# A change to a kernel

A Trainium2 kernel in Tile for eight cores. Each change is traced through the code before it is run; then its result is given, and at the end why.

## The inputs

From the reference program:

~~~python
kernel_name = 'mk_decoder_postln_d1_seqx_r4_542f23'
~~~

The reference program's inputs, by name, type and shape, before any split over the cores:

~~~text
x: bfloat16 [8, 512, 256]
ctx_1024: bfloat16 [8, 512, 256]
L0_attn_Wqkv: bfloat16 [256, 768]
L0_attn_Wout: bfloat16 [256, 256]
L0_xattn_w_q: bfloat16 [256, 256]
L0_xattn_b_q: bfloat16 [256]
L0_xattn_w_k: bfloat16 [256, 256]
L0_xattn_b_k: bfloat16 [256]
L0_xattn_w_v: bfloat16 [256, 256]
L0_xattn_b_v: bfloat16 [256]
L0_xattn_w_o: bfloat16 [256, 256]
L0_xattn_b_o: bfloat16 [256]
L0_ffn_gate_w: bfloat16 [8, 256]
L0_ffn_we_gate: bfloat16 [8, 256, 256]
L0_ffn_we_up: bfloat16 [8, 256, 256]
L0_ffn_we_down: bfloat16 [8, 256, 256]
L0_ffn_ws_gate: bfloat16 [512, 256]
L0_ffn_ws_up: bfloat16 [512, 256]
L0_ffn_ws_down: bfloat16 [256, 512]
~~~

## The kernel

This version passes the check below.

~~~python
import numpy as np
import ml_dtypes
import concourse.bass as bass
from concourse import mybir
BF = mybir.dt.bfloat16
F32 = mybir.dt.float32
U32 = mybir.dt.uint32
ALU = mybir.AluOpType
ACTF = mybir.ActivationFunctionType
AX = mybir.AxisListType
T = 512
D = 256
H = 16
HD = 16
E = 8
LIMIT = 60.0
CAP = 1280
NB = 4
EPS = 1e-5
def input_shard_spec():
    s = ("core_a", "core_b", "hbm")
    return {
        "x": (s, None, None),
        "ctx_1024": (s, None, None),
        "L0_ffn_we_gate": (s, None, None),
        "L0_ffn_we_up": (s, None, None),
        "L0_ffn_we_down": (s, None, None),
    }
def _consts():
    bf = ml_dtypes.bfloat16
    inv_freq = 1.0 / 10000.0 ** (np.arange(0, HD, 2, dtype=np.float32) / HD)
    freqs = np.arange(T, dtype=np.float32)[:, None] * inv_freq[None, :]
    emb = np.concatenate([freqs, freqs], -1)
    cos = np.tile(np.cos(emb).T, (8, 1))
    sin = np.tile(np.sin(emb).T, (8, 1))
    p = np.arange(128)
    hm = (p[:, None] // HD == np.arange(8)[None, :])
    ident = np.eye(128)
    upper = (p[:, None] < p[None, :])
    mask = np.repeat(hm[:, :, None], 128, 2).reshape(128, 1024)
    cb = np.concatenate([ident, upper, np.ones((128, 128)), hm, cos, sin, mask], 1).astype(bf)
    iota = np.tile(np.arange(8, dtype=np.float32), (128, 1))
    cf = np.concatenate([np.eye(128), iota, hm], 1).astype(np.float32)
    r = np.arange(8)
    prior = np.tile((r[None, :] < r[:, None]).astype(np.float32)[:, None, :], (1, 128, 1))
    return cb, cf, prior
class K:
    pass
def load_all(k, tc, ins):
    nc = tc.nc
    cb, cf, prior = _consts()
    k.cb_d = nc.inline_tensor(cb, name="cst_bf")
    k.cf_d = nc.inline_tensor(cf, name="cst_f32")
    k.prior_d = nc.inline_tensor(prior, name="cst_prior")
    p = k.pers
    k.x = p.tile([128, 4, D], BF, name="x")
    k.ctx = p.tile([128, 4, D], BF, name="ctx")
    k.ci = p.tile([128, 392], BF, name="ci")
    k.cs = p.tile([128, 1024], BF, name="cs")
    k.mask = p.tile([128, 8, 128], BF, name="mask")
    k.cf = p.tile([128, 144], F32, name="cf")
    k.prior = p.tile([128, 8], F32, name="prior")
    k.wk_ = p.tile([128, 2, D], BF, name="wk_")
    k.wq_ = p.tile([128, 2, D], BF, name="wq_")
    k.wv_ = p.tile([128, 2, D], BF, name="wv_")
    k.wout = p.tile([128, 2, D], BF, name="wout")
    k.xw = p.tile([128, 4, 2, D], BF, name="xw")
    k.bq = p.tile([128, 2], BF, name="bq")
    k.bvo = p.tile([1, 2, D], BF, name="bvo")
    k.gw = p.tile([8, D], BF, name="gw")
    k.wn = p.tile([128, 3, 2, D], BF, name="wn")
    k.wsn = p.tile([128, 2, 4, D], BF, name="wsn")
    k.wsd = p.tile([128, 2, 2, D], BF, name="wsd")
    k.ident, k.upper, k.ones, k.hmb = k.ci[:, 0:128], k.ci[:, 128:256], k.ci[:, 256:384], k.ci[:, 384:392]
    k.cos, k.sin = k.cs[:, 0:512], k.cs[:, 512:1024]
    k.identf, k.iota8, k.hm = k.cf[:, 0:128], k.cf[:, 128:136], k.cf[:, 136:144]
    r2 = lambda a: a.rearrange("(n p) d -> p n d", p=128)
    W = ins["L0_attn_Wqkv"]
    nc.scalar.dma_start(out=k.ci[:], in_=k.cb_d[:, 0:392])
    nc.sync.dma_start(out=k.x[:], in_=r2(ins["x"][0]))
    nc.scalar.dma_start(out=k.wk_[:], in_=r2(W[:, 256:512]))
    nc.sync.dma_start(out=k.wq_[:], in_=r2(W[:, 0:256]))
    nc.scalar.dma_start(out=k.cs[:], in_=k.cb_d[:, 392:1416])
    nc.sync.dma_start(out=k.mask[:], in_=k.cb_d[:, 1416:2440].rearrange("p (h t) -> p h t", h=8))
    nc.scalar.dma_start(out=k.wv_[:], in_=r2(W[:, 512:768]))
    for i, n in enumerate(("gate", "up", "down")):
        nc.sync.dma_start(out=k.wn[:, i], in_=r2(ins["L0_ffn_we_" + n][0]))
    nc.sync.dma_start(out=k.wout[:], in_=r2(ins["L0_attn_Wout"]))
    nc.sync.dma_start(out=k.cf[:], in_=k.cf_d[:, :])
    nc.sync.dma_start(out=k.ctx[:], in_=r2(ins["ctx_1024"][0]))
    for i, n in enumerate(("q", "k", "v", "o")):
        nc.sync.dma_start(out=k.xw[:, i], in_=r2(ins["L0_xattn_w_" + n]))
    with nc.allow_non_contiguous_dma(reason="small bias column load"):
        nc.sync.dma_start(out=k.bq[:], in_=ins["L0_xattn_b_q"].rearrange("(n p) -> p n", p=128))
    nc.sync.dma_start(out=k.bvo[:, 0], in_=ins["L0_xattn_b_v"].rearrange("(o d) -> o d", o=1))
    nc.sync.dma_start(out=k.bvo[:, 1], in_=ins["L0_xattn_b_o"].rearrange("(o d) -> o d", o=1))
    nc.sync.dma_start(out=k.gw[:], in_=ins["L0_ffn_gate_w"][:, :])
    for i, n in enumerate(("gate", "up")):
        nc.sync.dma_start(out=k.wsn[:, i], in_=r2(ins["L0_ffn_ws_" + n]))
    nc.sync.dma_start(out=k.wsd[:], in_=ins["L0_ffn_ws_down"][:, :].rearrange("(n p) (c i) -> p n c i", p=128, c=2))
    pid = nc.sync.partition_id()
    nc.sync.dma_start(out=k.prior[:], in_=k.prior_d[bass.ds(pid, 1), :, :].rearrange("o p r -> p (o r)"))
def transpose_to(k, nc, dst, srcs, evac):
    ps = k.pm.tile([128, len(srcs), 128], BF, name="tp", tag="m")
    for i, s in enumerate(srcs):
        nc.tensor.transpose(ps[:, i], s, k.ident)
    evac(dst, ps[:])
def input_T(k, tc, dst, src, evs):
    nc = tc.nc
    for d in range(2):
        transpose_to(k, nc, dst[:, d].rearrange("p (n t) -> p n t", t=128),
                     [src[:, n, d * 128:(d + 1) * 128] for n in range(4)], evs[d])
def rotated(k, tc, w, name, eng):
    r = k.pers.tile([128, 2, D], BF, name=name)
    sv = w[:].rearrange("p n (i two) -> p n i two", two=2)
    dv = r[:].rearrange("p n (i two) -> p n i two", two=2)
    eng.tensor_scalar(dv[:, :, :, 0], sv[:, :, :, 1], -1.0, 1.0, ALU.mult, ALU.mult)
    eng.tensor_copy(dv[:, :, :, 1], sv[:, :, :, 0])
    return r
def self_k(k, tc, t):
    nc = tc.nc
    c = slice(t * 128, (t + 1) * 128)
    ps = k.pm.tile([128, T], F32, name="qp", tag="m")
    pr = k.pm.tile([128, T], F32, name="qr", tag="m")
    for d in range(2):
        nc.tensor.matmul(ps[:], lhsT=k.wk_[:, d, c], rhs=k.xT[:, d], start=(d == 0), stop=(d == 1))
    for d in range(2):
        nc.tensor.matmul(pr[:], lhsT=k.wkr[:, d, c], rhs=k.xT[:, d], start=(d == 0), stop=(d == 1))
    a = k.wk.tile([128, T], BF, name="ra")
    b = k.wk.tile([128, T], BF, name="rb")
    nc.vector.tensor_tensor(a[:], ps[:], k.cos, ALU.mult)
    nc.vector.tensor_tensor(b[:], pr[:], k.sin, ALU.mult)
    nc.vector.tensor_tensor(k.sK[:, t], a[:], b[:], ALU.add)
def mask_q(k, tc, q, qm, engs):
    for t in range(2):
        if engs[t] is tc.nc.vector:
            engs[t].tensor_tensor(qm[:, t], q[:, t].unsqueeze(1).to_broadcast([128, 8, 128]), k.mask[:], ALU.mult)
        else:
            for h in range(8):
                engs[t].tensor_scalar(qm[:, t, h], q[:, t], k.hm[:, h:h + 1], 1.0, ALU.mult, ALU.mult)
def self_q(k, tc, b, engs=None):
    nc = tc.nc
    tok = slice(b * 128, (b + 1) * 128)
    ps = k.pm.tile([128, 2, 2, 128], F32, name="sq", tag="m")
    for i, w in enumerate((k.wq_, k.wqr)):
        for t in range(2):
            for d in range(2):
                nc.tensor.matmul(ps[:, i, t], lhsT=w[:, d, t * 128:(t + 1) * 128], rhs=k.xT[:, d, tok], start=(d == 0), stop=(d == 1))
    a = k.wk.tile([128, 2, 128], BF, name="qa")
    c = k.wk.tile([128, 2, 128], BF, name="qb")
    nc.vector.tensor_tensor(a[:], ps[:, 0], k.cos[:, tok].unsqueeze(1).to_broadcast([128, 2, 128]), ALU.mult)
    nc.vector.tensor_tensor(c[:], ps[:, 1], k.sin[:, tok].unsqueeze(1).to_broadcast([128, 2, 128]), ALU.mult)
    q = k.qp.tile([128, 2, 128], BF, name="q")
    nc.vector.tensor_tensor(q[:], a[:], c[:], ALU.add)
    qm = k.qp.tile([128, 2, 8, 128], BF, name="qm")
    mask_q(k, tc, q, qm, engs or (nc.vector, nc.gpsimd))
    return q, qm
def vproj_half(k, tc, va, half, srcT, w, bias, ev):
    nc = tc.nc
    ps = k.pm.tile([128, 2, D], F32, name="vps", tag="m")
    for j in range(2):
        n = half * 2 + j
        for d in range(2):
            nc.tensor.matmul(ps[:, j], lhsT=srcT[:, d, n * 128:(n + 1) * 128], rhs=w(d), start=(d == 0), stop=(d == 1 and bias is None))
        if bias is not None:
            nc.tensor.matmul(ps[:, j], lhsT=k.ones[0:1, :], rhs=bias, start=False, stop=True)
    ev(va[:, half * 2:half * 2 + 2, :, 0:HD], ps[:].rearrange("p j (h c) -> p j h c", c=HD))
def cross_w(k, tc, i, ev):
    transpose_to(k, tc.nc, k.xwT[:, i].rearrange("p a (b c) -> p (a b) c", c=128),
                 [k.xw[:, i, b, a * 128:(a + 1) * 128] for a in range(2) for b in range(2)], ev)
def cross_k(k, tc, t, ev):
    nc = tc.nc
    ps = k.pm.tile([128, T], F32, name="xk", tag="m")
    for d in range(2):
        nc.tensor.matmul(ps[:], lhsT=k.xwT[:, 1, d, t * 128:(t + 1) * 128], rhs=k.cT[:, d], start=(d == 0), stop=(d == 1))
    ev(k.xK[:, t], ps[:])
def cross_q(k, tc, x1T, engs=None):
    nc = tc.nc
    ps = k.pm.tile([128, 2, 128], F32, name="xq", tag="m")
    for t in range(2):
        for d in range(2):
            nc.tensor.matmul(ps[:, t], lhsT=k.xwT[:, 0, d, t * 128:(t + 1) * 128], rhs=x1T[:, d], start=(d == 0), stop=(d == 1))
    q = k.qp.tile([128, 2, 128], BF, name="xq_")
    nc.vector.tensor_tensor(q[:], ps[:], k.bqf[:].unsqueeze(2).to_broadcast([128, 2, 128]), ALU.add)
    qm = k.qp.tile([128, 2, 8, 128], BF, name="xqm", bufs=4)
    mask_q(k, tc, q, qm, engs or (nc.vector, nc.gpsimd))
    return q, qm
def gate_w(k, tc):
    nc = tc.nc
    ps = k.pm.tile([128, 2, 8], BF, name="gps", tag="m")
    for d in range(2):
        nc.tensor.transpose(ps[:, d], k.gw[:, d * 128:(d + 1) * 128], k.ident[0:8, 0:8])
    nc.vector.tensor_copy(k.gwT[:], ps[:])
def shared_w(k, tc, e, m):
    nc = tc.nc
    blk = (lambda a, b: k.wsn[:, m, e * 2 + b, a * 128:(a + 1) * 128]) if m < 2 else (
        lambda a, b: k.wsd[:, b, e, a * 128:(a + 1) * 128])
    ev = nc.vector.tensor_copy if m < 2 else (lambda o, i: nc.vector.tensor_scalar(o, i, 0.5, None, ALU.mult))
    transpose_to(k, nc, k.wsT[:, e, m].rearrange("p a (b c) -> p (a b) c", c=128),
                 [blk(a, b) for a in range(2) for b in range(2)], ev)
def weight(k, e, m, a):
    if e >= 8:
        return k.wsT[:, e - 8, m, a]
    o = (m * 2 + a) * D
    return k.wT[:, e, o:o + D]
def norms(k, tc, src, n, dst):
    nc = tc.nc
    sq = k.wk.tile([128, 2, n * 128], BF, name=f"nsq{n}")
    nc.gpsimd.tensor_tensor(sq[:], src, src, ALU.mult)
    yield 0.0, 4
    ps = k.pm.tile([128, 16, n], F32, name="nps", tag="m")
    for t in range(2):
        for j in range(n):
            nc.tensor.matmul(ps[:, t * 8:(t + 1) * 8, j], lhsT=sq[:, t, j * 128:(j + 1) * 128], rhs=k.hmb, start=True, stop=True)
    nc.vector.tensor_reduce(dst, ps[:], AX.X, ALU.max)
    yield 0.05 * n, 0
def bound(k, tc):
    nc = tc.nc
    nq = k.sm.tile([128, 2, 2, 16], F32, name="nq")
    nc.vector.tensor_reduce(nq[:, 0], k.nq[:].rearrange("p f b h -> p f h b"), AX.X, ALU.max)
    nc.vector.tensor_copy(nq[:, 1], k.nk[:])
    yield 0.0, 1
    ps = k.pm.tile([32, 2, 128], F32, name="bps", tag="m")
    for i in range(2):
        nc.tensor.transpose(ps[:, i], nq[:, i].rearrange("p f h -> p (f h)"), k.identf)
    mx = k.sm.tile([32, 2], F32, name="bmx")
    nc.vector.tensor_reduce(mx[:], ps[:], AX.X, ALU.max)
    pr = k.sm.tile([32, 1], F32, name="bpr")
    nc.vector.tensor_tensor(pr[:], mx[:, 0:1], mx[:, 1:2], ALU.mult)
    nc.vector.tensor_scalar(k.safe[:], pr[:], (4.0 * LIMIT) ** 2, None, ALU.is_le)
    yield 0.3, 0
class Phase:
    def __init__(self, k, tc, Km, VA, q):
        self.k, self.tc, self.Km, self.VA, self.q = k, tc, Km, VA, q
        self.s, self.pt, self.pv = {}, {}, {}
    def qk(self, b, u):
        k, nc = self.k, self.tc.nc
        t, g, kp = u // 4, u // 2 % 2, u % 2
        s = k.ps.tile([128, 2, 4, 128], F32, name="s", tag="s")
        for j in range(2):
            kt = kp * 2 + j
            nc.tensor.matmul(s[:, j].rearrange("p h q -> p (h q)"), lhsT=self.Km[:, t, kt * 128:(kt + 1) * 128],
                             rhs=self.q[b][:, t, g * 4:g * 4 + 4].rearrange("p h q -> p (h q)"), start=True, stop=True)
        self.s[b, u] = s
    def exp(self, b, u):
        k, nc = self.k, self.tc.nc
        pt = k.pp.tile([128, 2, 4, 128], BF, name="pt")
        nc.scalar.activation(pt[:], self.s.pop((b, u))[:], ACTF.Exp, scale=0.25)
        self.pt[b, u] = pt
    def av(self, b, u):
        k, nc = self.k, self.tc.nc
        if u == 1:
            self.pv[b] = k.pv.tile([128, H, HD + 1], F32, name="pv", tag="pv")
        pts = [self.pt.pop((b, u - 1)), self.pt.pop((b, u))]
        for hh in range(4):
            h = u // 2 * 4 + hh
            for kt in range(4):
                nc.tensor.matmul(self.pv[b][:, h], lhsT=pts[kt // 2][:, kt % 2, hh], rhs=self.VA[:, kt, h],
                                 start=(kt == 0), stop=(kt == 3))
def normalise(k, tc, pv):
    nc = tc.nc
    rc = k.sm.tile([128, H], F32, name="rc")
    nc.vector.reciprocal(rc[:], pv[:, :, HD])
    att = k.wk.tile([128, D], BF, name="att")
    nc.vector.tensor_tensor(att[:].rearrange("p (h c) -> p h c", c=HD), pv[:, :, 0:HD],
                            rc[:].unsqueeze(2).to_broadcast([128, H, HD]), ALU.mult)
    return att
def safe_attention(k, tc, qm, Km, VA):
    nc = tc.nc
    pv = k.pv.tile([128, H, HD + 1], F32, name="pv", tag="pv")
    for h in range(H):
        s = k.pm.tile([128, T], F32, name="fs", tag="m")
        nc.tensor.matmul(s[:], lhsT=qm[:, h // 8, h % 8], rhs=Km[:, h // 8], start=True, stop=True)
        mx = k.sm.tile([128, 1], F32, name="fmx")
        nc.vector.tensor_reduce(mx[:], s[:], AX.X, ALU.max)
        nc.vector.tensor_scalar(mx[:], mx[:], -0.25, None, ALU.mult)
        pr = k.wk.tile([128, 4, 128], BF, name="fp")
        nc.scalar.activation(pr[:].rearrange("p n t -> p (n t)"), s[:], ACTF.Exp, bias=mx[:], scale=0.25)
        pt = k.wk.tile([128, 4, 128], BF, name="fpt")
        transpose_to(k, nc, pt[:], [pr[:, n] for n in range(4)], nc.vector.tensor_copy)
        for kt in range(4):
            nc.tensor.matmul(pv[:, h], lhsT=pt[:, kt], rhs=VA[:, kt, h], start=(kt == 0), stop=(kt == 3))
    return normalise(k, tc, pv)
def layernorm(k, tc, h, out):
    nc = tc.nc
    st = k.sm.tile([128, 6], F32, name="st")
    mv = k.sm.tile([128, 2], F32, name="mv")
    nc.vector.bn_stats(st[:], h)
    nc.vector.bn_aggr(mv[:], st[:])
    ve = k.sm.tile([128, 1], F32, name="ve")
    nc.vector.tensor_scalar(ve[:], mv[:, 1:2], EPS, None, ALU.add)
    rs = k.sm.tile([128, 1], F32, name="rs")
    nc.gpsimd.tensor_tensor(rs[:], ve[:], k.mhalf[:], ALU.pow)
    yield 0.0, 2
    nc.vector.tensor_scalar(out, h, mv[:, 0:1], rs[:], ALU.subtract, ALU.mult)
def post_attn(k, tc, att, w, resid, bias, x1):
    nc = tc.nc
    aT = k.wk.tile([128, 2, 128], BF, name="aT")
    ps = k.pm.tile([128, 2, 128], BF, name="atp", tag="m")
    for d in range(2):
        nc.tensor.transpose(ps[:, d], att[:, d * 128:(d + 1) * 128], k.ident)
    nc.vector.tensor_copy(aT[:], ps[:])
    yield 0.15, 1
    po = k.pm.tile([128, D], F32, name="po", tag="m")
    h = k.wk.tile([128, D], F32, name="hres")
    if bias is not None:
        nc.tensor.matmul(po[:], lhsT=k.ones[0:1, :], rhs=bias, start=True, stop=False)
    for d in range(2):
        nc.tensor.matmul(po[:], lhsT=aT[:, d], rhs=w(d), start=(d == 0 and bias is None), stop=(d == 1))
    nc.vector.tensor_tensor(h[:], po[:], resid, ALU.add)
    yield 0.3, 0
    yield from layernorm(k, tc, h[:], x1)
def transpose_f32(k, tc, x1, dsts):
    nc = tc.nc
    ps = k.pm.tile([128, 2, 128], F32, name="xtp", tag="m")
    for d in range(2):
        nc.tensor.transpose(ps[:, d], x1[:, d * 128:(d + 1) * 128], k.identf)
    for o in dsts:
        nc.vector.tensor_copy(o, ps[:])
def route(k, tc, b, x2Tf):
    nc = tc.nc
    lp = k.pm.tile([128, 8], F32, name="lp", tag="m")
    for d in range(2):
        nc.tensor.matmul(lp[:], lhsT=x2Tf[:, d], rhs=k.gwT[:, d], start=(d == 0), stop=(d == 1))
    lg = k.sm.tile([128, 8], F32, name="lg")
    nc.vector.tensor_copy(lg[:], lp[:])
    mx = k.sm.tile([128, 8], F32, name="mx")
    ix = k.sm.tile([128, 8], U32, name="ix")
    nc.vector.max(mx[:], lg[:])
    nc.vector.max_index(ix[:], mx[:], lg[:])
    ixf = k.sm.tile([128, 2], F32, name="ixf")
    nc.vector.tensor_copy(ixf[:], ix[:, 0:2])
    oh = k.sm.tile([128, 2, 8], F32, name="oh")
    nc.vector.tensor_tensor(oh[:], k.iota8.unsqueeze(1).to_broadcast([128, 2, 8]), ixf[:].unsqueeze(2).to_broadcast([128, 2, 8]), ALU.is_equal)
    nc.vector.tensor_tensor(k.sel[:, b], oh[:, 0], oh[:, 1], ALU.add)
    ex = k.sm.tile([128, 8], F32, name="ex")
    nc.vector.tensor_scalar(ex[:], mx[:], mx[:, 0:1], None, ALU.subtract)
    z = k.sm.tile([128, 1], F32, name="z")
    nc.scalar.activation(ex[:], ex[:], ACTF.Exp, accum_out=z[:])
    yield 0.1, 1
    den = k.sm.tile([128, 1], F32, name="den")
    nc.vector.scalar_tensor_tensor(den[:], z[:], 1e-20, ex[:, 1:2], ALU.mult, ALU.add)
    nc.vector.tensor_tensor(den[:], den[:], ex[:, 0:1], ALU.add)
    nc.vector.reciprocal(den[:], den[:])
    w = k.sm.tile([128, 2], F32, name="w")
    nc.vector.tensor_scalar(w[:], ex[:, 0:2], den[:], 0.5, ALU.mult, ALU.mult)
    w1 = k.sm.tile([128, 8], F32, name="w1")
    nc.vector.tensor_scalar(w1[:], oh[:, 1], w[:, 1:2], None, ALU.mult)
    nc.vector.scalar_tensor_tensor(k.wts[:, b], oh[:, 0], w[:, 0:1], w1[:], ALU.mult, ALU.add)
def count_send(k, tc, cc, every, sem):
    nc = tc.nc
    cp = k.pm.tile([128, 9], F32, name="cp", tag="m")
    for m in range(4):
        nc.tensor.matmul(cp[:, 0:8], lhsT=k.ones, rhs=k.sel[:, m], start=(m == 0), stop=(m == 3))
    nc.tensor.matmul(cp[:, 8:9], lhsT=k.ones[0:32, :], rhs=k.safe[:], start=True, stop=True)
    cnt = k.sm.tile([128, 9], F32, name="cnt")
    nc.vector.tensor_copy(cnt[:], cp[:])
    inc = cc.remote_dma_broadcast_einops(every[:], cnt[:], remote_sem=sem, repeat="R p f -> S p R f")
    cc.wait_inc(sem, inc, acquire=[every[:]])
def local_pos(k, tc):
    nc = tc.nc
    cl = k.pm.tile([128, 4, 8], F32, name="cl", tag="m")
    for n in range(4):
        for m in range(n + 1):
            nc.tensor.matmul(cl[:, n], lhsT=k.upper if m == n else k.ones, rhs=k.sel[:, m], start=(m == 0), stop=(m == n))
    loc = k.sm.tile([128, 4, 8], F32, name="loc")
    nc.vector.tensor_copy(loc[:], cl[:])
    return loc
def capacity(k, tc, every, loc, comb):
    nc = tc.nc
    m = k.sm.tile([128, 8, 8], F32, name="cm")
    nc.vector.tensor_tensor(m[:], every[:, :, 0:8], k.prior[:].unsqueeze(2).to_broadcast([128, 8, 8]), ALU.mult)
    off = k.sm.tile([128, 8], F32, name="off")
    nc.vector.tensor_reduce(off[:], m[:].rearrange("p r e -> p e r"), AX.X, ALU.add)
    pos = k.sm.tile([128, 4, 8], F32, name="pos")
    nc.vector.tensor_tensor(pos[:], loc[:], off[:].unsqueeze(1).to_broadcast([128, 4, 8]), ALU.add)
    nc.vector.scalar_tensor_tensor(comb[:], pos[:], float(CAP), k.wts[:], ALU.is_lt, ALU.mult)
PAIRS = ((8, 9), (0, 1), (2, 3), (4, 5), (6, 7))
def moe(k, tc, x2T, x2, y0, eo, tail=False):
    nc = tc.nc
    for n, pr in enumerate(PAIRS):
        act = k.ap.tile([128, 2, 2, 128], BF, name="act")
        g = k.pm.tile([128, 2, 2, 128], F32, name="g", tag="m")
        u = k.pm.tile([128, 2, 2, 128], F32, name="u", tag="m")
        s = k.wk.tile([128, 2, 2, 128], F32, name="sil")
        s2 = k.wk.tile([128, 2, 2, 128], BF, name="sil2")
        f = lambda a: a.rearrange("p j i t -> p (j i t)")
        for m, ps in ((0, g), (1, u)):
            for j, e in enumerate(pr):
                for it in range(2):
                    for d in range(2):
                        nc.tensor.matmul(ps[:, j, it], lhsT=weight(k, e, m, d)[:, it * 128:(it + 1) * 128], rhs=x2T[:, d], start=(d == 0), stop=(d == 1))
            if m == 0:
                nc.scalar.activation(f(s[:]), f(g[:]), ACTF.Tanh, scale=0.5)
                yield 0.53, 0
        nc.vector.scalar_tensor_tensor(f(s2[:]), f(s[:]), 1.0, f(g[:]), ALU.add, ALU.mult)
        if n in POOL_MOE:
            us = k.wk.tile([128, 2, 2, 128], BF, name="us")
            nc.scalar.copy(f(us[:]), f(u[:]))
            nc.gpsimd.tensor_tensor(f(act[:]), f(us[:]), f(s2[:]), ALU.mult)
        else:
            nc.vector.tensor_tensor(f(act[:]), f(u[:]), f(s2[:]), ALU.mult)
        yield 0.53, 2
        if n == 0:
            y = k.pm.tile([128, D], F32, name="y", tag="m")
            for j in range(2):
                for it in range(2):
                    nc.tensor.matmul(y[:], lhsT=act[:, j, it], rhs=weight(k, 8 + j, 2, it), start=(j == 0 and it == 0), stop=(j == 1 and it == 1))
            nc.vector.tensor_tensor(y0, y[:], x2, ALU.add)
        else:
            y = k.pm.tile([128, 2, D], F32, name="ye", tag="m")
            for j in range(2):
                for it in range(2):
                    nc.tensor.matmul(y[:, j], lhsT=act[:, j, it], rhs=weight(k, pr[j], 2, it), start=(it == 0), stop=(it == 1))
            (nc.scalar.copy if n % 2 else nc.vector.tensor_copy)(eo[:, pr[0]:pr[0] + 2], y[:])
        yield 0.5, 0
def combine(k, tc, b, comb, eo, y0, out):
    nc = tc.nc
    dg = k.wk.tile([128, 8, 128], BF, name="dg")
    for e in range(8):
        if e % 2:
            nc.vector.tensor_scalar(dg[:, e], k.ident, comb[:, b, e:e + 1], None, ALU.mult)
        else:
            nc.scalar.activation(dg[:, e], k.ident, ACTF.Copy, scale=comb[:, b, e:e + 1])
    y = k.pv.tile([128, D], F32, name="yc", tag="pv")
    for e in range(8):
        nc.tensor.matmul(y[:], lhsT=dg[:, e], rhs=eo[:, e], start=(e == 0), stop=(e == 7))
    h = k.wk.tile([128, D], F32, name="hres")
    nc.vector.tensor_tensor(h[:], y[:], y0, ALU.add)
    yield 1.0, 0
    yield from layernorm(k, tc, h[:], out)
def drain(*gens):
    gens = list(gens)
    while gens:
        gens = [g for g in gens if next(g, None) is not None]
def output(k, tc, cc, out, b, mine, dst, sem):
    nc = tc.nc
    inc = cc.remote_dma_broadcast_einops(dst[:], mine[:], remote_sem=sem, repeat="R p f -> S p R f")
    cc.wait_inc(sem, inc, acquire=[dst[:]])
    nc.sync.dma_start(out=out[:, b * 128:(b + 1) * 128].rearrange("r p d -> p r d"), in_=dst[:])
class Fillers:
    def __init__(self):
        self.step, self.urgent, self.queue, self.credit = 0, [], [], 0.0
    def add(self, gen, urgent=False, delay=0):
        (self.urgent if urgent else self.queue).append([self.step + delay, gen])
    def tick(self, budget, live=2):
        self.credit = min(self.credit + budget, 1.2)
        for item in list(self.urgent):
            while item[0] <= self.step:
                r = next(item[1], None)
                if r is None:
                    self.urgent.remove(item)
                    break
                self.credit -= r[0]
                item[0] = self.step + r[1]
        progress = True
        while self.credit > 0 and progress and self.queue:
            progress = False
            for item in self.queue[:live]:
                if item[0] <= self.step:
                    r = next(item[1], None)
                    progress = True
                    if r is None:
                        self.queue.remove(item)
                    else:
                        self.credit -= r[0]
                        item[0] = self.step + r[1]
                    break
        self.step += 1
    @property
    def busy(self):
        return bool(self.urgent or self.queue)
def simple(pe, *fs):
    def gen():
        for f in fs:
            f()
            yield pe, 0
    return gen()
POOL_MOE = (1, 3)
def kernel(tc, ins, outs):
    nc = tc.nc
    out = outs[0]
    k = K()
    ET = mybir.EngineType
    from contextlib import ExitStack
    with ExitStack() as es:
        k.pers = es.enter_context(tc.sbuf_pool(name="pers", bufs=1))
        k.wk = es.enter_context(tc.sbuf_pool(name="wk", bufs=2))
        k.qp = es.enter_context(tc.sbuf_pool(name="qp", bufs=2))
        k.ap = es.enter_context(tc.sbuf_pool(name="ap", bufs=3))
        k.sm = es.enter_context(tc.sbuf_pool(name="sm", bufs=2))
        k.pp = es.enter_context(tc.sbuf_pool(name="pp", bufs=5))
        k.ps = es.enter_context(tc.psum_pool(name="ps", bufs=2))
        k.pm = es.enter_context(tc.psum_pool(name="pm", bufs=3))
        k.pv = es.enter_context(tc.psum_pool(name="pvp", bufs=1))
        p = k.pers
        cast = nc.vector.tensor_copy
        k.mhalf = p.tile([128, 1], F32, name="mhalf")
        k.sel = p.tile([128, 4, 8], BF, name="sel")
        k.wts = p.tile([128, 4, 8], F32, name="wts")
        k.nq = p.tile([128, 2, 4, 16], F32, name="nq")
        k.nk = p.tile([128, 2, 16], F32, name="nk")
        k.safe = p.tile([32, 1], BF, name="safe")
        k.xT = p.tile([128, 2, T], BF, name="xT")
        k.cT = p.tile([128, 2, T], BF, name="cT")
        k.sK = p.tile([128, 2, T], BF, name="sK")
        k.xK = p.tile([128, 2, T], BF, name="xK")
        k.sV = p.tile([128, 4, H, HD + 1], BF, name="sV")
        k.xV = p.tile([128, 4, H, HD + 1], BF, name="xV")
        k.xwT = p.tile([128, 4, 2, D], BF, name="xwT")
        k.bqf = p.tile([128, 2], F32, name="bqf")
        k.gwT = p.tile([128, 2, 8], F32, name="gwT")
        k.wsT = p.tile([128, 2, 3, 2, D], BF, name="wsT")
        k.wTm = p.tile([128, 3, 2, D], BF, name="wTm")
        k.wT = p.tile([128, 8, 3 * 2 * D], BF, name="wT")
        x1 = p.tile([128, 4, D], F32, name="x1")
        x2 = p.tile([128, 4, D], F32, name="x2")
        y0 = p.tile([128, 4, D], F32, name="y0")
        x2T = p.tile([128, 4, 2, 128], BF, name="x2T")
        eo = p.tile([128, 4, 8, D], BF, name="eo")
        every = p.tile([128, 8, 9], F32, name="everycnt")
        comb = p.tile([128, 4, 8], F32, name="comb")
        mine = p.tile([128, 4, D], BF, name="mine")
        dst = [p.tile([128, 8, D], BF, name=f"every{b}") for b in range(NB)]
        unsafe = p.tile([128, 1], mybir.dt.int32, name="unsafe")
        def expert_w():
            for m in range(3):
                transpose_to(k, nc, k.wTm[:, m].rearrange("p a (b c) -> p (a b) c", c=128),
                             [k.wn[:, m, b, a * 128:(a + 1) * 128] for a in range(2) for b in range(2)], cast)
                if m < 2:
                    yield 0.3, 0
            with tc.collective(replica_groups=[list(range(8))], shared_outs=[k.wT[:]], sems=1) as cc:
                (recv,) = cc.sems
                inc = cc.remote_dma_broadcast_einops(k.wT[:], k.wTm[:].rearrange("p m a d -> p (m a d)"), remote_sem=recv, repeat="R p f -> S p R f")
                cc.wait_inc(recv, inc, acquire=[k.wT[:]])
            yield 0.3, 0
        F = Fillers()
        load_all(k, tc, ins)
        nc.gpsimd.memset(k.mhalf[:], -0.5)
        nc.gpsimd.memset(k.sV[:, :, :, HD:HD + 1], 1.0)
        nc.gpsimd.memset(k.xV[:, :, :, HD:HD + 1], 1.0)
        es2 = es.enter_context(ExitStack())
        es2.enter_context(tc.manual_schedule(engines={ET.PE, ET.Activation, ET.DVE, ET.Pool}))
        k.wqr = rotated(k, tc, k.wq_, "wqr", nc.gpsimd)
        k.wkr = rotated(k, tc, k.wk_, "wkr", nc.vector)
        input_T(k, tc, k.xT, k.x, (nc.scalar.copy, cast))
        self_k(k, tc, 0)
        sq, xq = {}, {}
        sqm, xqm = {}, {}
        sq[0], sqm[0] = self_q(k, tc, 0, (nc.vector, nc.gpsimd))
        A = Phase(k, tc, k.sK, k.sV, sqm)
        X = Phase(k, tc, k.xK, k.xV, xqm)
        wv = lambda d: k.wv_[:, d]
        xwv = lambda d: k.xwT[:, 2, d]
        def q_next(b):
            sq[b], sqm[b] = self_q(k, tc, b)
            yield 0.6, 0
            yield from norms(k, tc, sq[b][:], 1, k.nq[:, 0, b])
        def end_self(b, att):
            yield from post_attn(k, tc, att, lambda d: k.wout[:, d], k.x[:, b], None, x1[:, b])
            yield 0, 1
            x1T = k.wk.tile([128, 2, 128], BF, name="x1T")
            transpose_f32(k, tc, x1[:, b], [x1T[:]])
            yield 0.3, 1
            xq[b], xqm[b] = cross_q(k, tc, x1T)
            yield 0.3, 0
            yield from norms(k, tc, xq[b][:], 1, k.nq[:, 1, b])
        def end_cross(b, att):
            yield from post_attn(k, tc, att, lambda d: k.xwT[:, 3, d], x1[:, b], k.bvo[0:1, 1], x2[:, b])
            yield 0, 1
            x2Tf = k.wk.tile([128, 2, 128], F32, name="x2Tf")
            transpose_f32(k, tc, x2[:, b], [x2Tf[:], x2T[:, b]])
            F.add(moe(k, tc, x2T[:, b], x2[:, b], y0[:, b], eo[:, b]), delay=1)
            yield 0.3, 1
            yield from route(k, tc, b, x2Tf)
        F.add(norms(k, tc, sq[0][:], 1, k.nq[:, 0, 0]), delay=3)
        F.add(expert_w(), delay=2)
        F.add(norms(k, tc, k.sK[:], 4, k.nk[:, 0]), delay=4)
        F.add(simple(0.3, lambda: input_T(k, tc, k.cT, k.ctx, (cast, cast))))
        F.add(simple(0.3, lambda: cross_w(k, tc, 0, cast), lambda: cast(k.bqf[:], k.bq[:]), lambda: cross_w(k, tc, 1, cast)))
        F.add(simple(0.5, lambda: cross_k(k, tc, 0, cast), lambda: cross_k(k, tc, 1, cast)))
        F.add(simple(0.3, lambda: cross_w(k, tc, 2, cast), lambda: cross_w(k, tc, 3, cast)))
        F.add(norms(k, tc, k.xK[:], 4, k.nk[:, 1]))
        F.add(simple(0.6, *[lambda h=h: vproj_half(k, tc, k.xV, h, k.cT, xwv, k.bvo[0:1, 0], cast) for h in range(2)]))
        F.add(simple(0.1, lambda: gate_w(k, tc)))
        F.add(simple(0.3, *[lambda e=e, m=m: shared_w(k, tc, e, m) for e in range(2) for m in range(3)]))
        units = [(ph, b, u) for ph in (A, X) for b in range(NB) for u in range(8)]
        units[0][0].qk(0, 0)
        units[1][0].qk(0, 1)
        self_k(k, tc, 1)
        for h in range(2):
            vproj_half(k, tc, k.sV, h, k.xT, wv, None, cast)
        for i, (ph, b, u) in enumerate(units):
            ph.exp(b, u)
            if i + 2 < len(units):
                units[i + 2][0].qk(*units[i + 2][1:])
            if u % 2:
                ph.av(b, u)
            if ph is A and u == 1 and b + 1 < NB:
                F.add(q_next(b + 1), urgent=True)
            if u == 7:
                att = normalise(k, tc, ph.pv.pop(b))
                F.add((end_self if ph is A else end_cross)(b, att), urgent=True, delay=1)
            F.tick(0.3 if ph is A else 0.8)
            if i == 40:
                F.add(bound(k, tc))
        if True:
            oc = es2.enter_context(tc.collective(replica_groups=[list(range(8))], shared_outs=[every[:]] + [d[:] for d in dst], sems=5))
            while F.urgent:
                F.tick(0.8)
            count_send(k, tc, oc, every, oc.sems[0])
            loc = local_pos(k, tc)
            while F.busy:
                F.tick(3.0, live=3)
            capacity(k, tc, every, loc, comb)
            gens = [combine(k, tc, b, comb, eo[:, b], y0[:, b], mine[:, b]) for b in range(NB)]
            for b in range(NB):
                drain(gens[b])
                output(k, tc, oc, out, b, mine[:, b], dst[b], oc.sems[1 + b])
            es2.close()
~~~

## The check

Each version is built for the chip and then run in the instruction-level simulator with its race detector on. The run must end, and the outputs must be finite and agree with the reference within bounds. A version can fail by a data race, a semaphore race, a deadlock, NaN or inf, wrong values, a read of memory that it has not written, or a refusal by the build. The simulator fills memory that was never written with NaN and refuses most reads of bytes that still belong to an earlier tile. Tile gives a tile its slot at its first write; tiles of one tag take their slots in the order in which the code first writes them, while other ready work may be reordered; a deadlock over slots is found when the kernel is built.

## Change 1, to the kernel above

~~~diff
--- before.py
+++ after.py
@@ -76,17 +76,17 @@
     k.identf, k.iota8, k.hm = k.cf[:, 0:128], k.cf[:, 128:136], k.cf[:, 136:144]
     r2 = lambda a: a.rearrange("(n p) d -> p n d", p=128)
     W = ins["L0_attn_Wqkv"]
-    nc.scalar.dma_start(out=k.ci[:], in_=k.cb_d[:, 0:392])
     nc.sync.dma_start(out=k.x[:], in_=r2(ins["x"][0]))
-    nc.scalar.dma_start(out=k.wk_[:], in_=r2(W[:, 256:512]))
+    nc.sync.dma_start(out=k.ci[:], in_=k.cb_d[:, 0:392])
     nc.sync.dma_start(out=k.wq_[:], in_=r2(W[:, 0:256]))
-    nc.scalar.dma_start(out=k.cs[:], in_=k.cb_d[:, 392:1416])
+    nc.sync.dma_start(out=k.wk_[:], in_=r2(W[:, 256:512]))
+    nc.sync.dma_start(out=k.cs[:], in_=k.cb_d[:, 392:1416])
     nc.sync.dma_start(out=k.mask[:], in_=k.cb_d[:, 1416:2440].rearrange("p (h t) -> p h t", h=8))
-    nc.scalar.dma_start(out=k.wv_[:], in_=r2(W[:, 512:768]))
+    nc.sync.dma_start(out=k.cf[:], in_=k.cf_d[:, :])
+    nc.sync.dma_start(out=k.wv_[:], in_=r2(W[:, 512:768]))
     for i, n in enumerate(("gate", "up", "down")):
         nc.sync.dma_start(out=k.wn[:, i], in_=r2(ins["L0_ffn_we_" + n][0]))
     nc.sync.dma_start(out=k.wout[:], in_=r2(ins["L0_attn_Wout"]))
-    nc.sync.dma_start(out=k.cf[:], in_=k.cf_d[:, :])
     nc.sync.dma_start(out=k.ctx[:], in_=r2(ins["ctx_1024"][0]))
     for i, n in enumerate(("q", "k", "v", "o")):
         nc.sync.dma_start(out=k.xw[:, i], in_=r2(ins["L0_xattn_w_" + n]))
@@ -117,24 +117,26 @@
     eng.tensor_scalar(dv[:, :, :, 0], sv[:, :, :, 1], -1.0, 1.0, ALU.mult, ALU.mult)
     eng.tensor_copy(dv[:, :, :, 1], sv[:, :, :, 0])
     return r
-def self_k(k, tc, t):
+def self_k(k, tc, t, tok):
     nc = tc.nc
     c = slice(t * 128, (t + 1) * 128)
-    ps = k.pm.tile([128, T], F32, name="qp", tag="m")
-    pr = k.pm.tile([128, T], F32, name="qr", tag="m")
-    for d in range(2):
-        nc.tensor.matmul(ps[:], lhsT=k.wk_[:, d, c], rhs=k.xT[:, d], start=(d == 0), stop=(d == 1))
-    for d in range(2):
-        nc.tensor.matmul(pr[:], lhsT=k.wkr[:, d, c], rhs=k.xT[:, d], start=(d == 0), stop=(d == 1))
-    a = k.wk.tile([128, T], BF, name="ra")
-    b = k.wk.tile([128, T], BF, name="rb")
-    nc.vector.tensor_tensor(a[:], ps[:], k.cos, ALU.mult)
-    nc.vector.tensor_tensor(b[:], pr[:], k.sin, ALU.mult)
-    nc.vector.tensor_tensor(k.sK[:, t], a[:], b[:], ALU.add)
+    n = tok.stop - tok.start
+    ps = k.pm.tile([128, n], F32, name="qp", tag="m")
+    pr = k.pm.tile([128, n], F32, name="qr", tag="m")
+    for d in range(2):
+        nc.tensor.matmul(ps[:], lhsT=k.wk_[:, d, c], rhs=k.xT[:, d, tok], start=(d == 0), stop=(d == 1))
+    for d in range(2):
+        nc.tensor.matmul(pr[:], lhsT=k.wkr[:, d, c], rhs=k.xT[:, d, tok], start=(d == 0), stop=(d == 1))
+    a = k.wk.tile([128, n], BF, name=f"ra{n}")
+    b = k.wk.tile([128, n], BF, name=f"rb{n}")
+    nc.vector.tensor_tensor(a[:], ps[:], k.cos[:, tok], ALU.mult)
+    nc.vector.tensor_tensor(b[:], pr[:], k.sin[:, tok], ALU.mult)
+    nc.vector.tensor_tensor(k.sK[:, t, tok], a[:], b[:], ALU.add)
 def mask_q(k, tc, q, qm, engs):
     for t in range(2):
         if engs[t] is tc.nc.vector:
-            engs[t].tensor_tensor(qm[:, t], q[:, t].unsqueeze(1).to_broadcast([128, 8, 128]), k.mask[:], ALU.mult)
+            for g in (slice(0, 4), slice(4, 8)):
+                engs[t].tensor_tensor(qm[:, t, g], q[:, t].unsqueeze(1).to_broadcast([128, 4, 128]), k.mask[:, g], ALU.mult)
         else:
             for h in range(8):
                 engs[t].tensor_scalar(qm[:, t, h], q[:, t], k.hm[:, h:h + 1], 1.0, ALU.mult, ALU.mult)
@@ -207,7 +209,7 @@
     nc = tc.nc
     sq = k.wk.tile([128, 2, n * 128], BF, name=f"nsq{n}")
     nc.gpsimd.tensor_tensor(sq[:], src, src, ALU.mult)
-    yield 0.0, 4
+    yield 0.0, 6
     ps = k.pm.tile([128, 16, n], F32, name="nps", tag="m")
     for t in range(2):
         for j in range(n):
@@ -291,7 +293,7 @@
     nc.vector.tensor_scalar(ve[:], mv[:, 1:2], EPS, None, ALU.add)
     rs = k.sm.tile([128, 1], F32, name="rs")
     nc.gpsimd.tensor_tensor(rs[:], ve[:], k.mhalf[:], ALU.pow)
-    yield 0.0, 2
+    yield 0.0, 3
     nc.vector.tensor_scalar(out, h, mv[:, 0:1], rs[:], ALU.subtract, ALU.mult)
 def post_attn(k, tc, att, w, resid, bias, x1):
     nc = tc.nc
@@ -302,7 +304,7 @@
     nc.vector.tensor_copy(aT[:], ps[:])
     yield 0.15, 1
     po = k.pm.tile([128, D], F32, name="po", tag="m")
-    h = k.wk.tile([128, D], F32, name="hres")
+    h = k.wk.tile([128, D], F32, name="hres", bufs=3)
     if bias is not None:
         nc.tensor.matmul(po[:], lhsT=k.ones[0:1, :], rhs=bias, start=True, stop=False)
     for d in range(2):
@@ -376,63 +378,57 @@
     nc.vector.tensor_tensor(pos[:], loc[:], off[:].unsqueeze(1).to_broadcast([128, 4, 8]), ALU.add)
     nc.vector.scalar_tensor_tensor(comb[:], pos[:], float(CAP), k.wts[:], ALU.is_lt, ALU.mult)
 PAIRS = ((8, 9), (0, 1), (2, 3), (4, 5), (6, 7))
-def moe(k, tc, x2T, x2, y0, eo, tail=False):
-    nc = tc.nc
-    for n, pr in enumerate(PAIRS):
-        act = k.ap.tile([128, 2, 2, 128], BF, name="act")
-        g = k.pm.tile([128, 2, 2, 128], F32, name="g", tag="m")
-        u = k.pm.tile([128, 2, 2, 128], F32, name="u", tag="m")
-        s = k.wk.tile([128, 2, 2, 128], F32, name="sil")
-        s2 = k.wk.tile([128, 2, 2, 128], BF, name="sil2")
-        f = lambda a: a.rearrange("p j i t -> p (j i t)")
-        for m, ps in ((0, g), (1, u)):
-            for j, e in enumerate(pr):
-                for it in range(2):
-                    for d in range(2):
-                        nc.tensor.matmul(ps[:, j, it], lhsT=weight(k, e, m, d)[:, it * 128:(it + 1) * 128], rhs=x2T[:, d], start=(d == 0), stop=(d == 1))
-            if m == 0:
-                nc.scalar.activation(f(s[:]), f(g[:]), ACTF.Tanh, scale=0.5)
-                yield 0.53, 0
-        nc.vector.scalar_tensor_tensor(f(s2[:]), f(s[:]), 1.0, f(g[:]), ALU.add, ALU.mult)
-        if n in POOL_MOE:
-            us = k.wk.tile([128, 2, 2, 128], BF, name="us")
-            nc.scalar.copy(f(us[:]), f(u[:]))
-            nc.gpsimd.tensor_tensor(f(act[:]), f(us[:]), f(s2[:]), ALU.mult)
-        else:
-            nc.vector.tensor_tensor(f(act[:]), f(u[:]), f(s2[:]), ALU.mult)
-        yield 0.53, 2
-        if n == 0:
-            y = k.pm.tile([128, D], F32, name="y", tag="m")
-            for j in range(2):
-                for it in range(2):
-                    nc.tensor.matmul(y[:], lhsT=act[:, j, it], rhs=weight(k, 8 + j, 2, it), start=(j == 0 and it == 0), stop=(j == 1 and it == 1))
-            nc.vector.tensor_tensor(y0, y[:], x2, ALU.add)
-        else:
-            y = k.pm.tile([128, 2, D], F32, name="ye", tag="m")
-            for j in range(2):
-                for it in range(2):
-                    nc.tensor.matmul(y[:, j], lhsT=act[:, j, it], rhs=weight(k, pr[j], 2, it), start=(it == 0), stop=(it == 1))
-            (nc.scalar.copy if n % 2 else nc.vector.tensor_copy)(eo[:, pr[0]:pr[0] + 2], y[:])
+def moe_pair(k, tc, n, x2T, x2, y0, eo):
+    nc = tc.nc
+    pr = PAIRS[n]
+    act = k.ap.tile([128, 2, 2, 128], BF, name="act")
+    s = k.wk.tile([128, 2, 2, 128], F32, name="sil", bufs=3)
+    s2 = k.wk.tile([128, 2, 2, 128], BF, name="sil2")
+    f = lambda a: a.rearrange("p j i t -> p (j i t)")
+    def up(m, ps):
+        for j, e in enumerate(pr):
+            for it in range(2):
+                for d in range(2):
+                    nc.tensor.matmul(ps[:, j, it], lhsT=weight(k, e, m, d)[:, it * 128:(it + 1) * 128], rhs=x2T[:, d], start=(d == 0), stop=(d == 1))
+    g = k.pm.tile([128, 2, 2, 128], F32, name="g", tag="m")
+    up(0, g)
+    yield 0.5, 1
+    nc.scalar.activation(f(s[:]), f(g[:]), ACTF.Tanh, scale=0.5)
+    nc.vector.scalar_tensor_tensor(f(s2[:]), f(s[:]), 1.0, f(g[:]), ALU.add, ALU.mult)
+    u = k.pm.tile([128, 2, 2, 128], F32, name="u", tag="m")
+    up(1, u)
+    nc.vector.tensor_tensor(f(act[:]), f(u[:]), f(s2[:]), ALU.mult)
+    yield 0.5, 2
+    if n == 0:
+        y = k.pm.tile([128, D], F32, name="y", tag="m")
+        for j in range(2):
+            for it in range(2):
+                nc.tensor.matmul(y[:], lhsT=act[:, j, it], rhs=weight(k, 8 + j, 2, it), start=(j == 0 and it == 0), stop=(j == 1 and it == 1))
+        nc.vector.tensor_tensor(y0, y[:], x2, ALU.add)
         yield 0.5, 0
+    else:
+        y = k.pm.tile([128, 2, D], F32, name="ye", tag="m")
+        for j in range(2):
+            for it in range(2):
+                nc.tensor.matmul(y[:, j], lhsT=act[:, j, it], rhs=weight(k, pr[j], 2, it), start=(it == 0), stop=(it == 1))
+        yield 0.5, 1
+        nc.scalar.copy(eo[:, pr[0]:pr[0] + 2], y[:])
+        yield 0.0, 0
 def combine(k, tc, b, comb, eo, y0, out):
     nc = tc.nc
     dg = k.wk.tile([128, 8, 128], BF, name="dg")
     for e in range(8):
-        if e % 2:
+        if e < 5:
             nc.vector.tensor_scalar(dg[:, e], k.ident, comb[:, b, e:e + 1], None, ALU.mult)
         else:
             nc.scalar.activation(dg[:, e], k.ident, ACTF.Copy, scale=comb[:, b, e:e + 1])
-    y = k.pv.tile([128, D], F32, name="yc", tag="pv")
+    yield 0.0, 0
+    y = k.pm.tile([128, D], F32, name="yc", tag="m")
     for e in range(8):
         nc.tensor.matmul(y[:], lhsT=dg[:, e], rhs=eo[:, e], start=(e == 0), stop=(e == 7))
-    h = k.wk.tile([128, D], F32, name="hres")
+    h = k.wk.tile([128, D], F32, name="hres", bufs=3)
     nc.vector.tensor_tensor(h[:], y[:], y0, ALU.add)
-    yield 1.0, 0
     yield from layernorm(k, tc, h[:], out)
-def drain(*gens):
-    gens = list(gens)
-    while gens:
-        gens = [g for g in gens if next(g, None) is not None]
 def output(k, tc, cc, out, b, mine, dst, sem):
     nc = tc.nc
     inc = cc.remote_dma_broadcast_einops(dst[:], mine[:], remote_sem=sem, repeat="R p f -> S p R f")
@@ -476,7 +472,6 @@
             f()
             yield pe, 0
     return gen()
-POOL_MOE = (1, 3)
 def kernel(tc, ins, outs):
     nc = tc.nc
     out = outs[0]
@@ -537,6 +532,8 @@
         F = Fillers()
         load_all(k, tc, ins)
         nc.gpsimd.memset(k.mhalf[:], -0.5)
+        warm = p.tile([128, 1], F32, name="warm")
+        nc.scalar.activation(warm[:], k.mhalf[:], ACTF.Exp)
         nc.gpsimd.memset(k.sV[:, :, :, HD:HD + 1], 1.0)
         nc.gpsimd.memset(k.xV[:, :, :, HD:HD + 1], 1.0)
         es2 = es.enter_context(ExitStack())
@@ -544,10 +541,11 @@
         k.wqr = rotated(k, tc, k.wq_, "wqr", nc.gpsimd)
         k.wkr = rotated(k, tc, k.wk_, "wkr", nc.vector)
         input_T(k, tc, k.xT, k.x, (nc.scalar.copy, cast))
-        self_k(k, tc, 0)
         sq, xq = {}, {}
         sqm, xqm = {}, {}
-        sq[0], sqm[0] = self_q(k, tc, 0, (nc.vector, nc.gpsimd))
+        sq[0], sqm[0] = self_q(k, tc, 0)
+        self_k(k, tc, 0, slice(0, 256))
+        self_k(k, tc, 0, slice(256, 512))
         A = Phase(k, tc, k.sK, k.sV, sqm)
         X = Phase(k, tc, k.xK, k.xV, xqm)
         wv = lambda d: k.wv_[:, d]
@@ -570,7 +568,8 @@
             yield 0, 1
             x2Tf = k.wk.tile([128, 2, 128], F32, name="x2Tf")
             transpose_f32(k, tc, x2[:, b], [x2Tf[:], x2T[:, b]])
-            F.add(moe(k, tc, x2T[:, b], x2[:, b], y0[:, b], eo[:, b]), delay=1)
+            for n in range(5):
+                F.add(moe_pair(k, tc, n, x2T[:, b], x2[:, b], y0[:, b], eo[:, b]), delay=1)
             yield 0.3, 1
             yield from route(k, tc, b, x2Tf)
         F.add(norms(k, tc, sq[0][:], 1, k.nq[:, 0, 0]), delay=3)
@@ -587,7 +586,7 @@
         units = [(ph, b, u) for ph in (A, X) for b in range(NB) for u in range(8)]
         units[0][0].qk(0, 0)
         units[1][0].qk(0, 1)
-        self_k(k, tc, 1)
+        self_k(k, tc, 1, slice(0, 512))
         for h in range(2):
             vproj_half(k, tc, k.sV, h, k.xT, wv, None, cast)
         for i, (ph, b, u) in enumerate(units):
@@ -602,19 +601,20 @@
                 att = normalise(k, tc, ph.pv.pop(b))
                 F.add((end_self if ph is A else end_cross)(b, att), urgent=True, delay=1)
             F.tick(0.3 if ph is A else 0.8)
-            if i == 40:
+            if i == 50:
                 F.add(bound(k, tc))
-        if True:
-            oc = es2.enter_context(tc.collective(replica_groups=[list(range(8))], shared_outs=[every[:]] + [d[:] for d in dst], sems=5))
-            while F.urgent:
-                F.tick(0.8)
-            count_send(k, tc, oc, every, oc.sems[0])
-            loc = local_pos(k, tc)
-            while F.busy:
-                F.tick(3.0, live=3)
-            capacity(k, tc, every, loc, comb)
-            gens = [combine(k, tc, b, comb, eo[:, b], y0[:, b], mine[:, b]) for b in range(NB)]
-            for b in range(NB):
-                drain(gens[b])
-                output(k, tc, oc, out, b, mine[:, b], dst[b], oc.sems[1 + b])
-            es2.close()
+            if i == 44:
+                oc = es2.enter_context(tc.collective(replica_groups=[list(range(8))], shared_outs=[every[:]] + [d[:] for d in dst], sems=5))
+        while F.urgent:
+            F.tick(0.8, live=3)
+        count_send(k, tc, oc, every, oc.sems[0])
+        loc = local_pos(k, tc)
+        while F.busy:
+            F.tick(1.2, live=3)
+        capacity(k, tc, every, loc, comb)
+        gens = [combine(k, tc, b, comb, eo[:, b], y0[:, b], mine[:, b]) for b in range(NB)]
+        for s in range(NB + 2):
+            for b in reversed(range(NB)):
+                if 0 <= s - b < 3 and next(gens[b], None) is None:
+                    output(k, tc, oc, out, b, mine[:, b], dst[b], oc.sems[1 + b])
+        es2.close()
~~~

### Trace

1. Diff in order.
- Load order: all loads on `nc.sync`, with `cf` earlier. Same tiles and sources.
- `self_k`: takes a token slice, tags `ra256/rb256/ra512/rb512`, "m" tiles.
- `mask_q`: two 4-head halves of `qm` and `k.mask`.
- `norms` delay 4→6 (holds `nsq1`/`nsq4`); `layernorm` delay 2→3 (holds `mv`, `rs`, `hres`).
- `hres` bufs=3.
- `moe`→five `moe_pair` generators. `g` and `ye` (tag "m") are now held over a yield; `sil` bufs=3; `us` is gone.
- `combine`: yields after `dg`; `yc` moves from tag "pv" to "m". Staged loop replaces `drain`.
- `warm` activation; `self_q` before `self_k`, which is split in two.
- `bound` at i==50, collective opened at i==44, tail ticks with live=3.

2. Loads. Every destination tile is still written by one DMA, and Tile orders readers. `ci`, `cf` and `wv_` keep their slices. Closed by Tile generating all semaphores.

3. `self_k(0, 0:256)` and `(256:512)` write `k.sK[:,0]` fully before `qk(0,0)` and `qk(0,1)`; `k.cos[:, tok]` has shape [128,n]. `self_k(k, tc, 1, slice(0, 512))` covers t=1 before u=4. The `mask_q` slices `qm[:, t, g]` and `k.mask[:, g]` are both [128,4,128], covering heads 0–7. `warm` reads `k.mhalf` after its memset.

4. SBUF, bytes per partition. Persistent: loads 28532, the rest (with `wT` 24576, `eo` 16384, `dst` 16384, x1/x2/y0 12288) 102962, padding and `warm` about 190. Pool wk: 4096+2048 (ra, rb), 2048 (qa, qb), 1024+4096 (nsq), 1024 att, 1024 aT, 3072 hres, 1024 x1T, 2048 x2Tf, 6144 sil, 2048 sil2, 4096 dg = 33792. qp 26624, ap 3072, pp 10240, sm about 2944. The total is about 208356. The Trainium skill's SBUF page gives about 208 KiB = 212992 usable. It fits with about 4.6 KB left.

5. PSUM: ps 2×2 banks, pm 3, pvp 1: eight banks, unchanged. `yc` is 1 KiB, in one bank. Matmul groups inside one `g` or `u` bank run one after another, so a later start clears only bits of finished groups, as the PSUM page of the Trainium skill describes.

6. The delays change when filler work is emitted. Is `xK`/`xV` still written before phase X reads it? Ticks by hand, budget 0.3:
- Step 1: q_next(1) costs 0.6; its norms resume at 7. Steps 2–4: `expert_w`; step 3 also starts norms0 (resumes at 9). Step 5: sK norms start (resume at 11).
- Step 9: credit 1.2, end_self(0) 0.3, q_next(2) 0.6, norms0 finishes 0.05, input_T 0.3 → −0.05.
- Steps 10, 11, 12: cross_w 0, `bqf` cast, cross_w 1. `cross_q` for b=0 comes at 14 and reads `xwT[:,0]` and `bqf`: both written.
- Step 15/16: cross_k 0. Step 23: cross_k 1. The first X `qk` is at i=30, so `xK` is complete.
- Steps 26, 27: cross_w 2 and 3. Step 28: `vproj_half` 0. Step 32: budget 0.8, credit −0.25+0.8−0.15=0.4, `vproj_half` 1. The first X `av` is at i=33. `xV` is complete one step earlier. Tight, but in order.
- Step 34: xK norms finish. Steps 33–35: gate and shared weights. The first `moe_pair` is at 46.

7. `nsq1` has two slots, now held six steps. q_next holds [8b+1, 8b+7], end_self's norms [8b+14, 8b+20], norms0 [3,9]. At step 9 the urgent q_next(2) takes one while norms0 still holds one and q_next(1) released at 7: two. At 14: q2 [9,15] and e0 [14,20]: two. At 17: e0 and q3: two. No third holder appears.

8. Can held "m" tiles block PE? A cycle needs three tiles held by suspended generators, followed by another "m" allocation ahead of the instructions that free them. Urgent generators evacuate before each yield, so only queued `moe_pair`s hold, one tile each. In the main loop `self.queue[:live]` with live=2 bounds it to two: one slot remains, and a resumed pair frees `g` before writing `u`.

9. In the urgent tail live=3, so three could be held when `end_cross(3)` or `count_send` allocates. Credits:
- Step 50: −0.3. Step 54: pair 3 `ye` and pair 4 `g` held (two). 55: bound starts; 56: bound ends. 57: −0.35. 60: 0.05. 61: −0.45. 63: −0.45, one `ye` held.
- 64: attention transpose with one held; then a `g` starts → −0.3. 65: `po` with one held; then `ye` → −0.3. 66: that `ye` is copied, `g` of pair 4 resumed → about 0.
- Exactly ≤0: 67 starts two `g`; 68 frees one and writes a `ye` (two held); 69: `xtp` takes the third slot; 70: `lp` with none held; 71: `ye` and `g`, two held.
- Slightly >0 by rounding: 66 also starts a `g`, resumed at 67; 68 has `ye` and `g` held, 69 `xtp` takes the third; 71 leaves two `g` held.
In both branches `cp` finds a third slot, is evacuated by `cnt`, and `cl` reuses it. The cycle does not form.

10. `while F.busy` with live=3 has no urgent work. Three pairs may each hold one; the resumed one frees `g` before `u`, and a pair starting `ye` holds nothing, so at most two others hold. `act` has three slots and at most three live owners. `sil` is written and read in one stage.

11. `bound` reads `nq` and `nk`. The last `nq[:,1,3]` write is at step 44 and `nk[:,1]` at 34; bound runs at 55, and `safe` is ready before `count_send`. `sel[:,3]` is written by route at 70.

12. The outer collective opens after i==44; `expert_w` left its own at step 4, so the two do not nest. `every` and `dst[b]` have no local accessor before their `wait_inc`, each on its own semaphore. `es2.close()` still closes it inside the manual schedule.

13. Combine loop: at s, b=s writes `dg`, b=s−1 does matmul and statistics, b=s−2 finishes, then `output`. s runs 0..5, so b=3 ends at s=5; each generator gets three `next` calls, the third None. `dg` has two slots: dg(s−2) was read at s−1. `mv`/`rs`: two live in two slots. `hres`: two of three. Every `output` is issued once.

14. Weighing: no certain fault found. The riskiest access is `cp` and `xtp` in tag "m" under live=3, closed by the credit count leaving two held; the second is `xV` at i=33, closed by step 32. What remains is an arithmetic slip in the ticks or unseen collective behaviour. A pass is forecast.

Verdict before the run: it passes the check (chance of passing: 85 in 100).

### Result

The version passed the check.

## Why change 1 passed

A near version read memory that it had not written, or went out of bounds:

~~~text
concourse.bass_interp.WorkerFailure: Worker process crashed during simulation: 1 (exit code 1), 2 (exit code 1), 3 (exit code 1), 4 (exit code 1), 5 (exit code 1), 6 (exit code 1), 7 (exit code 1), 8 (exit code 1)
Worker 1 raised RuntimeError: Attempt to read data for sbuf tensor nq_124 (id: 9) accessed memory that's partially uninitialized
(The other workers' errors are in this exception's `raised`, and on stderr.)
~~~

From that version to this one:

~~~diff
--- before.py
+++ after.py
@@ -602,5 +602,5 @@
                 F.add((end_self if ph is A else end_cross)(b, att), urgent=True, delay=1)
             F.tick(0.3 if ph is A else 0.8)
-            if i == 40:
+            if i == 50:
                 F.add(bound(k, tc))
             if i == 44:
~~~

`bound` reduces all of `k.nq`, a tile filled one slice at a time by separate filler generators. The code decides the case: nothing links `bound` to the last of those writes except the steps on which `Fillers` emits them. `end_self(3)` is added at i=31. It runs at steps 32 and 33, waits three steps in `layernorm` until 36, transposes at 37 and runs `cross_q` at 38. It then waits six in `norms`, so `k.nq[:, 1, 3]` is written at step 44.

`if i == 50: F.add(bound(k, tc))` runs after tick 50, so `bound` cannot start before step 51; by the credits it starts at 55.

With `if i == 40:` the queue was empty and credit was 0.9 at step 41, so `bound` read `k.nq` three steps before its last slice was written. The near run reports this: `nq_124` "partially uninitialized". The message does not name the slice, and `bound` has a second tile named `nq`. By the steps the slice is `k.nq[:, 1, 3]`: every other slice of `k.nq` was written by step 36, and both halves of the `nq` inside `bound` are written before they are read.

The kernel before the change also had 40. There the waits of 2 and 4 put the last write at step 41, and `tick` serves the urgent list before the queue, so the write was emitted just ahead of `bound`. This change's 3 and 6 used up that margin, and 50 restores it.

The trace in hindsight. The forecast was right. Step 11 decided it: the `nq[:,1,3]` write at 44 and `bound` at 55 both recount correctly. It gave the order as a fact and did not weigh that the old 40 would fail with the new delays; step 14 ranked `cp`/`xtp` and `xV` as riskier.

Step 2 is false: "Every destination tile is still written by one DMA". `wn` takes three, `xw` four, `bvo` two and `wsn` two, each into its own slice; the conclusion stands. Step 1 is false where it says that `g` is "now held over a yield": the old `moe` already yielded between the `Tanh` and the `scalar_tensor_tensor` that reads `g`. Only the hold on `ye` is new.

The byte total 208356, the credits from step 50 to 71 and the tag "m" holders recount as written. The pass settles, in this check, the slot count and the collective opened at i==44. Chip behaviour: not run.

To carry over. When yields or delays in hand-scheduled generators grow, recompute the step of the last slice write to each tile that another generator reads whole, and compare it with the first step on which that reader can be emitted.
